# Gated cross-attention and routed self-attention over batches, with layernorm and residuals

A Trainium2 kernel in Tile, and a series of changes to it. Each change is traced through the code, then its result is given.

For each batch the kernel normalises the `NT` row tiles in `xs` and transposes them into `yT`. It then runs cross-attention on the context `ct`, adds the gated projection to `xs`, and repeats the pattern with a normalised-query self-attention whose output is scaled by `gates`. In `attention`, TensorE computes scores and values in PSUM, ScalarE takes the exponentials, VectorE and GpSimd normalise, and the generators `prep1` and `prep2` prepare the next group of heads between the steps of the current one. Row maxima come from bf16 copies of queries and keys and travel by DMA into an extra row of `qa`, so the score matmul itself subtracts them. Tiles come from pools with a fixed number of slots per tag, and the order between engines follows from the recorded reads and writes of each tile.

## The inputs

The reference program's inputs, by name, type and shape:

~~~text
x: float32 [8, 1024, 512]
ctx_768: float32 [8, 1024, 384]
g_xattn: float32 [1]
g_ffn: float32 [1]
L0_xattn_Wq: float32 [512, 512]
L0_xattn_Wk: float32 [384, 512]
L0_xattn_Wv: float32 [384, 512]
L0_xattn_Wo: float32 [512, 512]
L0_xattn_bo: float32 [512]
L0_ffn_Wq: float32 [512, 512]
L0_ffn_bq: float32 [512]
L0_ffn_Wk: float32 [512, 512]
L0_ffn_bk: float32 [512]
L0_ffn_Wv: float32 [512, 512]
L0_ffn_bv: float32 [512]
L0_ffn_Wp: float32 [512, 512]
L0_ffn_bp: float32 [512]
L0_ffn_Wr: float32 [15, 512]
L0_ffn_br: float32 [15]
L0_ffn_Ws: float32 [2, 512]
L0_ffn_bs: float32 [2]
L0_ffn_temperature: float32 [16, 1, 1]
L0_ffn_query_embedding: float32 [16, 1, 32]
~~~

## The kernel

This version passes the check below.

~~~python
import math
from contextlib import ExitStack
import concourse.bass as bass
import concourse.tile as tile
from concourse import mybir
from concourse.bass import ts
from concourse.masks import make_identity
from concourse._compat import with_exitstack
F32 = mybir.dt.float32
BF16 = mybir.dt.bfloat16
AF = mybir.ActivationFunctionType
ALU = mybir.AluOpType
AX = mybir.AxisListType
P = 128
EPS = 1e-5
@with_exitstack
def tile_gated_block(
    ctx: ExitStack,
    tc: tile.TileContext,
    x: bass.AP,
    cT: bass.AP,
    g1: bass.AP,
    g2: bass.AP,
    wq1: bass.AP,
    wk1: bass.AP,
    wv1: bass.AP,
    wo1: bass.AP,
    bo1: bass.AP,
    wq2: bass.AP,
    bq2: bass.AP,
    wk2: bass.AP,
    bk2: bass.AP,
    wv2: bass.AP,
    bv2: bass.AP,
    wp2: bass.AP,
    bp2: bass.AP,
    wr2: bass.AP,
    br2: bass.AP,
    ws2: bass.AP,
    bs2: bass.AP,
    temp: bass.AP,
    qemb: bass.AP,
    out: bass.AP,
):
    nc = tc.nc
    B, N, D = x.shape
    DC = cT.shape[1]
    NT = N // P
    ND = D // P
    NDC = DC // P
    H = 512
    NH = N // H
    HD1, HD2 = 64, 32
    NH1, NH2 = D // HD1, D // HD2
    NS = ws2.shape[1]
    NR = wr2.shape[1]
    NG = NS + NR
    const = ctx.enter_context(tc.tile_pool(name="const", bufs=1))
    xpool = ctx.enter_context(tc.tile_pool(name="xpool", bufs=9))
    big = ctx.enter_context(tc.tile_pool(name="big", bufs=1))
    aug = ctx.enter_context(tc.tile_pool(name="aug", bufs=4))
    work = ctx.enter_context(tc.tile_pool(name="work", bufs=2))
    small = ctx.enter_context(tc.tile_pool(name="small", bufs=1))
    ps_gen = ctx.enter_context(tc.tile_pool(name="ps_gen", bufs=2, space=bass.MemoryType.PSUM))
    ps_sc = ctx.enter_context(tc.tile_pool(name="ps_sc", bufs=2, space=bass.MemoryType.PSUM))
    ps_av = ctx.enter_context(tc.tile_pool(name="ps_av", bufs=2, space=bass.MemoryType.PSUM))
    def load_x(b, t):
        xt = xpool.tile([P, D], F32, tag="x", name=f"x_{b}_{t}")
        nc.sync.dma_start(out=xt, in_=x[b, ts(t, P), :])
        return xt
    def load_ctx(b):
        ct = big.tile([P, NDC, N], F32, tag="ctx", name=f"ctx_{b}")
        nc.sync.dma_start(out=ct, in_=cT[b].rearrange("(c p) n -> p c n", p=P))
        return ct
    def load_w(ap, name):
        k, m = ap.shape
        w = const.tile([P, k // P, m], F32, tag=name, name=name)
        nc.gpsimd.dma_start(out=w, in_=ap.rearrange("(c p) m -> p c m", p=P))
        return w
    xs = [load_x(0, t) for t in range(NT)]
    ct = load_ctx(0)
    wv1_sb = load_w(wv1, "wv1")
    wq1_sb = load_w(wq1, "wq1")
    wk1_sb = load_w(wk1, "wk1")
    wo1_sb = load_w(wo1, "wo1")
    wv2_sb = load_w(wv2, "wv2")
    wq2_sb = load_w(wq2, "wq2")
    wk2_sb = load_w(wk2, "wk2")
    wp2_sb = load_w(wp2, "wp2")
    wg2_sb = const.tile([P, ND, NG], F32, tag="wg2", name="wg2_sb")
    nc.gpsimd.dma_start(out=wg2_sb[:, :, 0:NS], in_=ws2.rearrange("(c p) m -> p c m", p=P))
    nc.gpsimd.dma_start(out=wg2_sb[:, :, NS:NG], in_=wr2.rearrange("(c p) m -> p c m", p=P))
    def load_row(ap, name):
        r = const.tile([P, ap.shape[0]], F32, tag=name, name=name)
        nc.scalar.dma_start(out=r, in_=ap.partition_broadcast(P))
        return r
    bo_b = load_row(bo1, "bo_b")
    bv_b = load_row(bv2, "bv_b")
    bp_b = load_row(bp2, "bp_b")
    bg_b = const.tile([P, NG], F32, tag="bg_b", name="bg_b")
    nc.scalar.dma_start(out=bg_b[:, 0:NS], in_=bs2.partition_broadcast(P))
    nc.scalar.dma_start(out=bg_b[:, NS:NG], in_=br2.partition_broadcast(P))
    tg1 = load_row(g1, "tg1")
    tg2 = load_row(g2, "tg2")
    def load_cols(ap, name):
        c = const.tile([P, ND], F32, tag=name, name=name)
        nc.scalar.dma_start(out=c, in_=ap.rearrange("(c p) -> p c", p=P))
        return c
    bq_c = load_cols(bq2, "bq_c")
    bk_c = load_cols(bk2, "bk_c")
    qe_c = load_cols(qemb, "qe_c")
    sp_c = const.tile([P, ND], F32, tag="sp_c", name="sp_c")
    for j in range(P // HD2):
        nc.scalar.dma_start(
            out=sp_c[ts(j, HD2), :],
            in_=temp.rearrange("(c j) -> j c", j=P // HD2)[j].partition_broadcast(HD2),
        )
    ident = const.tile([P, P], F32, tag="ident", name="ident")
    make_identity(nc, ident)
    eps_t = const.tile([P, 1], F32, tag="eps_t", name="eps_t")
    nc.gpsimd.memset(eps_t, EPS)
    hsum = const.tile([P, P], F32, tag="hsum", name="hsum")
    nc.vector.memset(hsum, 0.0)
    for j in range(P // HD2):
        nc.vector.memset(hsum[ts(j, HD2), ts(j, HD2)], 1.0)
    nc.scalar.activation(tg1, tg1, AF.Tanh)
    nc.scalar.activation(tg2, tg2, AF.Tanh)
    nc.vector.tensor_scalar_mul(bo_b, bo_b, tg1)
    nc.vector.tensor_scalar_mul(bp_b, bp_b, tg2)
    with tc.tile_pool(name="sp", bufs=1) as spp:
        u = spp.tile([P, ND], F32, tag="u", name="sp_u")
        z = spp.tile([P, ND], F32, tag="z", name="sp_z")
        z2 = spp.tile([P, ND], F32, tag="z2", name="sp_z2")
        acc = spp.tile([P, ND], F32, tag="acc", name="sp_acc")
        nc.vector.tensor_scalar_mul(u, sp_c, -1.0)
        nc.vector.tensor_tensor(u, u, sp_c, ALU.min)
        nc.scalar.activation(u, u, AF.Exp)
        nc.vector.tensor_scalar_add(z, u, 2.0)
        nc.vector.reciprocal(z, z)
        nc.vector.tensor_tensor(z, z, u, ALU.mult)
        nc.vector.tensor_tensor(z2, z, z, ALU.mult)
        nc.vector.memset(acc, 1.0 / 19.0)
        for n in range(17, 0, -2):
            nc.vector.tensor_tensor(acc, acc, z2, ALU.mult)
            nc.vector.tensor_scalar_add(acc, acc, 1.0 / n)
        nc.vector.tensor_tensor(acc, acc, z, ALU.mult)
        nc.vector.tensor_scalar(sp_c, sp_c, 0.0, None, ALU.max)
        nc.vector.scalar_tensor_tensor(sp_c, acc, 2.0, sp_c, ALU.mult, ALU.add)
        nc.vector.tensor_scalar_mul(sp_c, sp_c, 1.0 / math.sqrt(HD2))
    def layernorm_T(xt, yT, t, key):
        st = small.tile([P, 6], F32, tag="st", name=f"st_{key}", bufs=2)
        mv = small.tile([P, 2], F32, tag="mv", name=f"mv_{key}", bufs=2)
        nc.vector.bn_stats(st, xt)
        nc.vector.bn_aggr(mv, st)
        rs = small.tile([P, 1], F32, tag="rs", name=f"rs_{key}", bufs=2)
        nc.scalar.activation(rs, mv[:, 1:2], AF.Ln, bias=eps_t)
        nc.scalar.activation(rs, rs, AF.Exp, scale=-0.5)
        xn = work.tile([P, D], F32, tag="wa", name=f"xn_{key}")
        nc.vector.tensor_scalar(xn, xt, mv[:, 0:1], rs, ALU.subtract, ALU.mult)
        pt = ps_gen.tile([P, ND, P], F32, tag="gen", name=f"pt_{key}")
        for c in range(ND):
            nc.tensor.transpose(pt[:, c, :], xn[:, ts(c, P)], ident)
        nc.scalar.copy(yT[:, :, ts(t, P)], pt)
    def project(ps, w, c, src, nk, cols):
        for k in range(nk):
            nc.tensor.matmul(
                ps, lhsT=w[:, k, ts(c, P)], rhs=src[:, k, cols], start=(k == 0), stop=(k == nk - 1)
            )
    def new_v(width, key):
        v = big.tile([P, NT, D // (2 * width), 3, width], F32, tag="v", name=f"v_{key}")
        nc.gpsimd.memset(v[:, :, :, 1, :], 1.0)
        return v
    def v_part(v, t):
        return v[:, t, :, 0:3:2, :]
    def by_pair(ap, width):
        return ap.rearrange("p (a b d) -> p a b d", b=2, d=width)
    def v_lhsT(v, c, head):
        return v[:, c, head // 2, head % 2 : head % 2 + 2, :].rearrange("p b d -> p (b d)")
    def new_aug(key):
        pairs = [
            (
                aug.tile([P, N], F32, tag="qa", name=f"qa_{key}_{i}"),
                aug.tile([P, N], F32, tag="ka", name=f"ka_{key}_{i}"),
            )
            for i in range(2)
        ]
        qb = aug.tile([P, N], BF16, tag="qb", name=f"qb_{key}", bufs=1)
        kb = aug.tile([P, N], BF16, tag="kb", name=f"kb_{key}", bufs=1)
        return pairs, qb, kb
    def maxima(heads, qb, kb, width, key):
        nh = len(heads)
        mx = small.tile([P, nh * NT, NH], F32, tag="mx", name=f"mx_{key}")
        for i in range(nh):
            for c in range(NT):
                for kh in range(NH):
                    ps = ps_gen.tile([P, H], F32, tag="gen", name=f"pm_{key}_{i}_{c}_{kh}")
                    nc.tensor.matmul(
                        ps,
                        lhsT=qb[ts(i, width), ts(c, P)],
                        rhs=kb[ts(i, width), ts(kh, H)],
                        start=True,
                        stop=True,
                    )
                    nc.vector.tensor_reduce(mx[:, i * NT + c, kh : kh + 1], ps, AX.X, ALU.max)
                    yield
        nm = small.tile([P, nh * NT], F32, tag="nm", name=f"nm_{key}")
        nc.vector.tensor_reduce(nm, mx, AX.X, ALU.max, negate=True)
        pr = ps_gen.tile([nh * NT, P], F32, tag="gen", name=f"pr_{key}")
        nc.tensor.transpose(pr, nm, ident)
        rows = small.tile([nh * NT, P], F32, tag="rows", name=f"rows_{key}")
        nc.scalar.copy(rows, pr)
        for i, (qa, ka, r) in enumerate(heads):
            nc.sync.dma_start(
                out=qa[r + width : r + width + 1, :].rearrange("o (c q) -> o c q", c=NT),
                in_=rows[ts(i, NT), :],
            )
        yield
    def prep1(b, c, yT, ct, got):
        pairs, qb, kb = got
        for qa, ka in pairs:
            nc.gpsimd.memset(ka[HD1 : HD1 + 1, :], 1.0)
        for h in range(NH):
            ps = ps_gen.tile([P, H], F32, tag="gen", name=f"pk_{b}_{c}_{h}")
            project(ps, wk1_sb, c, ct, NDC, ts(h, H))
            nc.vector.tensor_copy(kb[:, ts(h, H)], ps)
            for i, (qa, ka) in enumerate(pairs):
                nc.scalar.copy(ka[0:HD1, ts(h, H)], ps[ts(i, HD1), :])
            yield
        for h in range(NH):
            ps = ps_gen.tile([P, H], F32, tag="gen", name=f"pq_{b}_{c}_{h}")
            project(ps, wq1_sb, c, yT, ND, ts(h, H))
            nc.vector.tensor_scalar_mul(qb[:, ts(h, H)], ps, HD1**-0.5)
            for i, (qa, ka) in enumerate(pairs):
                nc.scalar.mul(qa[0:HD1, ts(h, H)], ps[ts(i, HD1), :], HD1**-0.5)
            yield
        yield from maxima([(*p, 0) for p in pairs], qb, kb, HD1, f"1_{b}_{c}")
    def prep2(b, c, yT, got):
        pairs, qb, kb = got
        heads = [(*pairs[j // 2], 64 * (j % 2)) for j in range(4)]
        bk, bq = bk_c[:, c : c + 1], bq_c[:, c : c + 1]
        qe, sp = qe_c[:, c : c + 1], sp_c[:, c : c + 1]
        for qa, ka, r in heads:
            nc.gpsimd.memset(ka[r + HD2 : r + HD2 + 1, :], 1.0)
        for h in range(NH):
            ps = ps_gen.tile([P, H], F32, tag="gen", name=f"pk2_{b}_{c}_{h}")
            project(ps, wk2_sb, c, yT, ND, ts(h, H))
            nc.vector.tensor_scalar(kb[:, ts(h, H)], ps, bk, None, ALU.add)
            for j, (qa, ka, r) in enumerate(heads):
                nc.scalar.activation(
                    ka[r : r + HD2, ts(h, H)], ps[ts(j, HD2), :], AF.Identity, bias=bk[ts(j, HD2)]
                )
            yield
        for h in range(NH):
            ps = ps_gen.tile([P, H], F32, tag="gen", name=f"pq2_{b}_{c}_{h}")
            project(ps, wq2_sb, c, yT, ND, ts(h, H))
            q = work.tile([P, H], F32, tag="wa", name=f"q_{b}_{c}_{h}")
            nc.scalar.activation(q, ps, AF.Identity, bias=bq)
            sq = work.tile([P, H], F32, tag="wb", name=f"sq_{b}_{c}_{h}", bufs=1)
            nc.gpsimd.tensor_tensor(sq, q, q, ALU.mult)
            yield
            pn = ps_gen.tile([P, H], F32, tag="gen", name=f"pn_{b}_{c}_{h}")
            nc.tensor.matmul(pn, lhsT=hsum, rhs=sq, start=True, stop=True)
            nc.scalar.activation(sq, pn, AF.Ln)
            nc.scalar.activation(sq, sq, AF.Exp, scale=-0.5)
            nc.gpsimd.tensor_tensor(q, q, sq, ALU.mult)
            yield
            nc.gpsimd.tensor_scalar(qb[:, ts(h, H)], q, qe, sp, ALU.add, ALU.mult)
            for j, (qa, ka, r) in enumerate(heads):
                nc.vector.tensor_scalar(
                    qa[r : r + HD2, ts(h, H)],
                    q[ts(j, HD2), :],
                    qe[ts(j, HD2)],
                    sp[ts(j, HD2)],
                    ALU.add,
                    ALU.mult,
                )
            yield
        yield from maxima(heads, qb, kb, HD2, f"2_{b}_{c}")
    def attention(kind, b, v, hT, make_prep, first, filler):
        width = HD1 if kind == 1 else HD2
        def pieces(item, s):
            if kind == 1:
                return [(0, HD1 + 1, 2 * s + j, item, 0) for j in range(2)]
            return [(64 * j, HD2 + 1, s, 2 * item + j, 64 * j) for j in range(2)]
        ns = NT // 2 if kind == 1 else NT
        preps, bufs = {0: first[0]}, {0: first[1]}
        todo = [
            (c, h, i, s) for c in range(ND) for h in range(NH) for i in range(2) for s in range(ns)
        ]
        avs, sums, exps = {}, {}, {}
        key = f"{kind}_{b}"
        def score(step):
            c, h, i, s = step
            qa, ka = bufs[c][0][i]
            ps = ps_sc.tile([P, 2, H], F32, tag="sc", name=f"sc_{key}_{c}_{i}_{h}_{s}")
            for j, (r, n, kc, _, _) in enumerate(pieces(2 * c + i, s)):
                nc.tensor.matmul(
                    ps[:, j, :],
                    lhsT=ka[r : r + n, ts(kc, P)],
                    rhs=qa[r : r + n, ts(h, H)],
                    start=True,
                    stop=True,
                )
            e = work.tile([P, 2, H], F32, tag="e", name=f"e_{key}_{c}_{i}_{h}_{s}")
            nc.scalar.activation(e, ps, AF.Exp)
            exps[step] = e
        def value(step):
            c, h, i, s = step
            if s == 0:
                avs[c, i, h] = ps_av.tile([P, H], F32, tag="av", name=f"av_{key}_{c}_{i}_{h}")
            av, e = avs[c, i, h], exps.pop(step)
            for j, (_, _, kc, head, o) in enumerate(pieces(2 * c + i, s)):
                nc.tensor.matmul(
                    av[o : o + 2 * width, :],
                    lhsT=v_lhsT(v, kc, head),
                    rhs=e[:, j, :],
                    start=(kc == 0),
                    stop=(kc == NT - 1),
                )
            if s == ns - 1:
                finish(c, i, h)
        def finish(c, i, h):
            av = avs.pop((c, i, h))
            if i == 0:
                sums[c, h] = work.tile([P, H], F32, tag="s", name=f"s_{key}_{c}_{h}", bufs=1)
            sm = sums[c, h]
            for j in range(1 if kind == 1 else 2):
                odd = (i if kind == 1 else j) * width
                o, l = 64 * j + odd, 64 * j + width - odd
                r = 64 * i + width * j
                nc.vector.tensor_copy(hT[r : r + width, c, ts(h, H)], av[o : o + width, :])
                nc.scalar.copy(sm[r : r + width, :], av[l : l + width, :])
            if i == 1:
                nc.vector.reciprocal(sm, sm)
                nc.gpsimd.tensor_tensor(hT[:, c, ts(h, H)], hT[:, c, ts(h, H)], sm, ALU.mult)
        def run(prep, n):
            for _ in range(n):
                if next(prep, "end") == "end":
                    return
        per_step = {1: 2, 2: 3}[kind]
        for step in filler:
            run(preps[0], 6)
            step()
        run(preps[0], 1000)
        score(todo[0])
        for n, step in enumerate(todo):
            c = step[0]
            if step[1:] == (0, 0, 0) and c + 1 < ND:
                bufs[c + 1] = new_aug(f"{key}_{c + 1}")
                preps[c + 1] = make_prep(c + 1, bufs[c + 1])
            if n + 1 < len(todo):
                if todo[n + 1][0] != c:
                    run(preps[c + 1], 1000)
                score(todo[n + 1])
            if c + 1 < ND:
                run(preps[c + 1], per_step)
            value(step)
    def out_project(ps, hT, w, t):
        for k in range(ND):
            nc.tensor.matmul(
                ps, lhsT=hT[:, k, ts(t, P)], rhs=w[:, k, :], start=(k == 0), stop=(k == ND - 1)
            )
    def gates(b, hT):
        lg = small.tile([P, NT, NG], F32, tag="lg", name=f"lg_{b}")
        m8 = small.tile([P, NT, 8], F32, tag="m8", name=f"m8_{b}")
        for t in range(NT):
            ps = ps_gen.tile([P, NG], F32, tag="gen", name=f"pg_{b}_{t}")
            out_project(ps, hT, wg2_sb, t)
            nc.vector.tensor_tensor(lg[:, t, :], ps, bg_b, ALU.add)
            nc.vector.max(m8[:, t, :], lg[:, t, NS:NG])
        ms = small.tile([P, NT, 1], F32, tag="ms", name=f"ms_{b}")
        nc.vector.tensor_reduce(ms, lg[:, :, 0:NS], AX.X, ALU.max)
        nc.vector.tensor_tensor(
            lg[:, :, 0:NS], lg[:, :, 0:NS], ms.to_broadcast([P, NT, NS]), ALU.subtract
        )
        m1 = m8[:, :, 0:1]
        nc.vector.tensor_tensor(
            lg[:, :, NS:NG], lg[:, :, NS:NG], m1.to_broadcast([P, NT, NR]), ALU.subtract
        )
        top = small.tile([P, NT, 3], F32, tag="top", name=f"top_{b}")
        nc.vector.tensor_tensor(top, m8[:, :, 0:3], m1.to_broadcast([P, NT, 3]), ALU.subtract)
        nc.scalar.activation(lg, lg, AF.Exp)
        nc.scalar.activation(top, top, AF.Exp)
        den = small.tile([P, NT, 2], F32, tag="den", name=f"den_{b}")
        nc.vector.tensor_reduce(den[:, :, 0:1], lg[:, :, 0:NS], AX.X, ALU.add)
        nc.vector.tensor_reduce(den[:, :, 1:2], lg[:, :, NS:NG], AX.X, ALU.add)
        nc.vector.reciprocal(den, den)
        sw = lg[:, :, 0:NS]
        nc.vector.tensor_tensor(sw, sw, den[:, :, 0:1].to_broadcast([P, NT, NS]), ALU.mult)
        rt = small.tile([P, NT, 1], F32, tag="rt", name=f"rt_{b}")
        nc.vector.tensor_reduce(rt, top, AX.X, ALU.add)
        nc.vector.tensor_tensor(rt, rt, den[:, :, 1:2], ALU.mult)
        nc.vector.tensor_tensor(rt, rt, sw[:, :, 1:2], ALU.mult)
        nc.vector.tensor_scalar_mul(rt, rt, 6.0)
        sh = small.tile([P, NT, 1], F32, tag="sh", name=f"sh_{b}")
        nc.vector.tensor_reduce(sh, sw, AX.X, ALU.add)
        nc.vector.tensor_tensor(sh, sh, sw[:, :, 0:1], ALU.mult)
        nc.vector.scalar_tensor_tensor(rt, sh, 2.0, rt, ALU.mult, ALU.add)
        nc.vector.tensor_scalar_mul(rt, rt, tg2)
        return rt
    for b in range(B):
        yT = big.tile([P, ND, N], F32, tag="yT", name=f"y1T_{b}")
        for t in range(NT):
            layernorm_T(xs[t], yT, t, f"1_{b}_{t}")
            nc.gpsimd.tensor_tensor(xs[t], xs[t], bo_b, ALU.add)
        v = new_v(HD1, f"1_{b}")
        def v1_step(t, v=v, ct=ct, b=b):
            ps = ps_gen.tile([P, D], F32, tag="gen", name=f"pv1_{b}_{t}")
            for k in range(NDC):
                nc.tensor.matmul(
                    ps,
                    lhsT=ct[:, k, ts(t, P)],
                    rhs=wv1_sb[:, k, :],
                    start=(k == 0),
                    stop=(k == NDC - 1),
                )
            nc.scalar.copy(v_part(v, t), by_pair(ps, HD1))
        hT = big.tile([P, ND, N], F32, tag="hT", name=f"h1T_{b}")
        got = new_aug(f"1_{b}_0")
        attention(
            1,
            b,
            v,
            hT,
            lambda c, g, b=b, yT=yT, ct=ct: prep1(b, c, yT, ct, g),
            (prep1(b, 0, yT, ct, got), got),
            [lambda t=t: v1_step(t) for t in range(NT)],
        )
        if b + 1 < B:
            ct = load_ctx(b + 1)
        yT = big.tile([P, ND, N], F32, tag="yT", name=f"y2T_{b}")
        for t in range(NT):
            ps = ps_gen.tile([P, D], F32, tag="gen", name=f"po1_{b}_{t}")
            out_project(ps, hT, wo1_sb, t)
            nc.vector.scalar_tensor_tensor(xs[t], ps, tg1, xs[t], ALU.mult, ALU.add)
            layernorm_T(xs[t], yT, t, f"2_{b}_{t}")
            nc.gpsimd.tensor_tensor(xs[t], xs[t], bp_b, ALU.add)
        v = new_v(HD2, f"2_{b}")
        def v2_step(t, v=v, yT=yT, b=b):
            ps = ps_gen.tile([P, D], F32, tag="gen", name=f"pv2_{b}_{t}")
            for k in range(ND):
                nc.tensor.matmul(
                    ps,
                    lhsT=yT[:, k, ts(t, P)],
                    rhs=wv2_sb[:, k, :],
                    start=(k == 0),
                    stop=(k == ND - 1),
                )
            nc.vector.tensor_tensor(
                v_part(v, t), by_pair(ps, HD2), by_pair(bv_b, HD2), ALU.add
            )
        hT = big.tile([P, ND, N], F32, tag="hT", name=f"h2T_{b}")
        got = new_aug(f"2_{b}_0")
        attention(
            2,
            b,
            v,
            hT,
            lambda c, g, b=b, yT=yT: prep2(b, c, yT, g),
            (prep2(b, 0, yT, got), got),
            [lambda t=t: v2_step(t) for t in range(NT)],
        )
        gate = gates(b, hT)
        nxt = []
        for t in range(NT):
            ps = ps_gen.tile([P, D], F32, tag="gen", name=f"po2_{b}_{t}")
            out_project(ps, hT, wp2_sb, t)
            nc.vector.scalar_tensor_tensor(xs[t], ps, gate[:, t, :], xs[t], ALU.mult, ALU.add)
            nc.sync.dma_start(out=out[b, ts(t, P), :], in_=xs[t])
            if b + 1 < B:
                nxt.append(load_x(b + 1, t))
        xs = nxt
_T = {"ctx_768": (0, 2, 1), "L0_ffn_Wq": (1, 0), "L0_ffn_Wk": (1, 0), "L0_ffn_Wv": (1, 0),
      "L0_ffn_Wp": (1, 0), "L0_ffn_Wr": (1, 0), "L0_ffn_Ws": (1, 0)}
_FLAT = ("L0_ffn_temperature", "L0_ffn_query_embedding")
_INS = [
    "x", "ctx_768", "g_xattn", "g_ffn",
    "L0_xattn_Wq", "L0_xattn_Wk", "L0_xattn_Wv", "L0_xattn_Wo", "L0_xattn_bo",
    "L0_ffn_Wq", "L0_ffn_bq", "L0_ffn_Wk", "L0_ffn_bk", "L0_ffn_Wv", "L0_ffn_bv",
    "L0_ffn_Wp", "L0_ffn_bp", "L0_ffn_Wr", "L0_ffn_br", "L0_ffn_Ws", "L0_ffn_bs",
    "L0_ffn_temperature", "L0_ffn_query_embedding",
]
def kernel(**inputs):
    import numpy as _np
    import concourse.bacc as _bacc
    from concourse.bass_utils import run_bass_kernel_spmd as _run
    nc = _bacc.Bacc("TRN2", target_bir_lowering=False, num_devices=1)
    arrays, args = {}, []
    for name in _INS:
        a = _np.asarray(inputs[name])
        if name in _T:
            a = a.transpose(_T[name])
        if name in _FLAT:
            a = a.reshape(-1)
        a = _np.ascontiguousarray(a)
        arrays[f"in_{name}"] = a
        args.append(nc.dram_tensor(f"in_{name}", a.shape, mybir.dt.from_np(a.dtype), kind="ExternalInput").ap())
    shape = tuple(_np.asarray(inputs["x"]).shape)
    args.append(nc.dram_tensor("out_0", shape, F32, kind="ExternalOutput").ap())
    with tile.TileContext(nc) as tc:
        tile_gated_block(tc, *args)
    r = _run(nc, [arrays], core_ids=[0])
    return r.results[0]["out_0"]
~~~

## The check

Each version is built for the chip and then run in the instruction-level simulator with its race detector on. The run must end, and the outputs must be finite and agree with the reference within bounds. A version can fail by a data race (a PSUM bank conflict among them), a semaphore race, a deadlock, NaN or inf, wrong values, a read of memory that it has not written, or a refusal by the build. The simulator fills memory that was never written with NaN and refuses most reads of bytes that still belong to an earlier tile. Tile gives a tile its slot at its first write; tiles of one tag take their slots in the order in which the code first writes them, while other ready work may be reordered; a deadlock over slots is found when the kernel is built.

## Change 1, to the kernel above

~~~diff
--- before.py
+++ after.py
@@ -56,7 +56,7 @@
     NR = wr2.shape[1]
     NG = NS + NR
     const = ctx.enter_context(tc.tile_pool(name="const", bufs=1))
-    xpool = ctx.enter_context(tc.tile_pool(name="xpool", bufs=9))
+    xpool = ctx.enter_context(tc.tile_pool(name="xpool", bufs=8))
     big = ctx.enter_context(tc.tile_pool(name="big", bufs=1))
     aug = ctx.enter_context(tc.tile_pool(name="aug", bufs=4))
     work = ctx.enter_context(tc.tile_pool(name="work", bufs=2))
@@ -147,20 +147,23 @@
         nc.vector.tensor_scalar(sp_c, sp_c, 0.0, None, ALU.max)
         nc.vector.scalar_tensor_tensor(sp_c, acc, 2.0, sp_c, ALU.mult, ALU.add)
         nc.vector.tensor_scalar_mul(sp_c, sp_c, 1.0 / math.sqrt(HD2))
-    def layernorm_T(xt, yT, t, key):
-        st = small.tile([P, 6], F32, tag="st", name=f"st_{key}", bufs=2)
-        mv = small.tile([P, 2], F32, tag="mv", name=f"mv_{key}", bufs=2)
+    def stats(xt, mv, t, key):
+        st = small.tile([P, 6], F32, tag="st", name=f"st_{key}_{t}", bufs=2)
         nc.vector.bn_stats(st, xt)
-        nc.vector.bn_aggr(mv, st)
-        rs = small.tile([P, 1], F32, tag="rs", name=f"rs_{key}", bufs=2)
-        nc.scalar.activation(rs, mv[:, 1:2], AF.Ln, bias=eps_t)
-        nc.scalar.activation(rs, rs, AF.Exp, scale=-0.5)
-        xn = work.tile([P, D], F32, tag="wa", name=f"xn_{key}")
-        nc.vector.tensor_scalar(xn, xt, mv[:, 0:1], rs, ALU.subtract, ALU.mult)
-        pt = ps_gen.tile([P, ND, P], F32, tag="gen", name=f"pt_{key}")
-        for c in range(ND):
-            nc.tensor.transpose(pt[:, c, :], xn[:, ts(c, P)], ident)
-        nc.scalar.copy(yT[:, :, ts(t, P)], pt)
+        nc.vector.bn_aggr(mv[:, t, :], st)
+    def layernorm_T(xs, mv, yT, key):
+        rs = small.tile([P, NT, 1], F32, tag="rs", name=f"rs_{key}")
+        nc.scalar.activation(rs, mv[:, :, 1:2], AF.Sqrt, bias=eps_t)
+        nc.vector.reciprocal(rs, rs)
+        for t in range(NT):
+            xn = work.tile([P, D], F32, tag="wa", name=f"xn_{key}_{t}")
+            nc.vector.tensor_scalar(
+                xn, xs[t], mv[:, t, 0:1], rs[:, t, :], ALU.subtract, ALU.mult
+            )
+            pt = ps_gen.tile([P, ND, P], F32, tag="gen", name=f"pt_{key}_{t}")
+            for c in range(ND):
+                nc.tensor.transpose(pt[:, c, :], xn[:, ts(c, P)], ident)
+            nc.scalar.copy(yT[:, :, ts(t, P)], pt)
     def project(ps, w, c, src, nk, cols):
         for k in range(nk):
             nc.tensor.matmul(
@@ -250,19 +253,24 @@
                     ka[r : r + HD2, ts(h, H)], ps[ts(j, HD2), :], AF.Identity, bias=bk[ts(j, HD2)]
                 )
             yield
+        rn = work.tile([P, NH, H], F32, tag="rn", name=f"rn_{b}_{c}", bufs=1)
+        qs = []
         for h in range(NH):
             ps = ps_gen.tile([P, H], F32, tag="gen", name=f"pq2_{b}_{c}_{h}")
             project(ps, wq2_sb, c, yT, ND, ts(h, H))
             q = work.tile([P, H], F32, tag="wa", name=f"q_{b}_{c}_{h}")
             nc.scalar.activation(q, ps, AF.Identity, bias=bq)
-            sq = work.tile([P, H], F32, tag="wb", name=f"sq_{b}_{c}_{h}", bufs=1)
-            nc.gpsimd.tensor_tensor(sq, q, q, ALU.mult)
-            yield
+            nc.gpsimd.tensor_tensor(rn[:, h, :], q, q, ALU.mult)
+            qs.append(q)
+            yield
+        for h in range(NH):
             pn = ps_gen.tile([P, H], F32, tag="gen", name=f"pn_{b}_{c}_{h}")
-            nc.tensor.matmul(pn, lhsT=hsum, rhs=sq, start=True, stop=True)
-            nc.scalar.activation(sq, pn, AF.Ln)
-            nc.scalar.activation(sq, sq, AF.Exp, scale=-0.5)
-            nc.gpsimd.tensor_tensor(q, q, sq, ALU.mult)
+            nc.tensor.matmul(pn, lhsT=hsum, rhs=rn[:, h, :], start=True, stop=True)
+            nc.vector.reciprocal(rn[:, h, :], pn)
+            yield
+        nc.scalar.activation(rn, rn, AF.Sqrt)
+        for h, q in enumerate(qs):
+            nc.gpsimd.tensor_tensor(q, q, rn[:, h, :], ALU.mult)
             yield
             nc.gpsimd.tensor_scalar(qb[:, ts(h, H)], q, qe, sp, ALU.add, ALU.mult)
             for j, (qa, ka, r) in enumerate(heads):
@@ -400,8 +408,11 @@
         return rt
     for b in range(B):
         yT = big.tile([P, ND, N], F32, tag="yT", name=f"y1T_{b}")
-        for t in range(NT):
-            layernorm_T(xs[t], yT, t, f"1_{b}_{t}")
+        mv = small.tile([P, NT, 2], F32, tag="mv", name=f"mv1_{b}")
+        for t in range(NT):
+            stats(xs[t], mv, t, f"1_{b}")
+        layernorm_T(xs, mv, yT, f"1_{b}")
+        for t in range(NT):
             nc.gpsimd.tensor_tensor(xs[t], xs[t], bo_b, ALU.add)
         v = new_v(HD1, f"1_{b}")
         def v1_step(t, v=v, ct=ct, b=b):
@@ -429,11 +440,14 @@
         if b + 1 < B:
             ct = load_ctx(b + 1)
         yT = big.tile([P, ND, N], F32, tag="yT", name=f"y2T_{b}")
+        mv = small.tile([P, NT, 2], F32, tag="mv", name=f"mv2_{b}")
         for t in range(NT):
             ps = ps_gen.tile([P, D], F32, tag="gen", name=f"po1_{b}_{t}")
             out_project(ps, hT, wo1_sb, t)
             nc.vector.scalar_tensor_tensor(xs[t], ps, tg1, xs[t], ALU.mult, ALU.add)
-            layernorm_T(xs[t], yT, t, f"2_{b}_{t}")
+            stats(xs[t], mv, t, f"2_{b}")
+        layernorm_T(xs, mv, yT, f"2_{b}")
+        for t in range(NT):
             nc.gpsimd.tensor_tensor(xs[t], xs[t], bp_b, ALU.add)
         v = new_v(HD2, f"2_{b}")
         def v2_step(t, v=v, yT=yT, b=b):
~~~

The change batches layernorm statistics per pass, swaps Ln/Exp for reciprocal and Sqrt, splits the query norm in `prep2` into separate loops around `rn`, and cuts `xpool` to eight buffers. Two things are to be checked: whether the `q` tiles held in `qs` fit the two slots of tag `wa` until their last use, and whether each `load_x` for the next batch can obtain a slot of `xpool`.

The kernel keeps all `NT` tiles of `xs` live in nine slots, and its loops over `NH = N // H` must cover every column, so `NT` is 4 or 8 and `NH` is 1 or 2. `qs` holds `NH` tiles of tag `wa`, which has two slots. `xn` belongs to `layernorm_T`, outside `attention`, and `run(preps[c + 1], 1000)` exhausts one `prep2` before the next is made. The last reads of each `q`, by `nc.gpsimd.tensor_scalar` and `nc.vector.tensor_scalar`, precede the next `prep2` in the code, so both slots are released by earlier lines.

In the last loop `nc.sync.dma_start(out=out[b, ts(t, P), :], in_=xs[t])` is the final access to `xs[t]`, and `load_x(b + 1, t)` is the next line that needs a slot of `xpool`. At most eight tiles hold its slots, and each load takes one whose accesses all stand before it. For space, `rn` needs `NH` times 2 KiB; the dropped tag `wb` returns 2 KiB and the ninth `x` slot returns `4 * D` bytes, so with `NH` at most 2 a partition's use grows by less than 2 KiB.

Verdict: it passes the check.

Result: the version passed the check.

## Change 2, to the kernel above

~~~diff
--- before.py
+++ after.py
@@ -56,7 +56,7 @@
     NR = wr2.shape[1]
     NG = NS + NR
     const = ctx.enter_context(tc.tile_pool(name="const", bufs=1))
-    xpool = ctx.enter_context(tc.tile_pool(name="xpool", bufs=9))
+    xpool = ctx.enter_context(tc.tile_pool(name="xpool", bufs=8))
     big = ctx.enter_context(tc.tile_pool(name="big", bufs=1))
     aug = ctx.enter_context(tc.tile_pool(name="aug", bufs=4))
     work = ctx.enter_context(tc.tile_pool(name="work", bufs=2))
~~~

The change lowers the buffer count of `xpool` from nine to eight. Two things are to be checked: whether all tiles of `xs` that are live together within a batch fit in eight slots, and whether each `load_x(b + 1, t)` writes its slot only after the store to `out` has read the tile that held it.

`xs = [load_x(0, t) for t in range(NT)]` fills one tile per row block, and every one stays live until the last loop of the batch. The kernel holds them in nine slots, so `NT` is at most nine. `H` is 512, or four blocks of `P`, and the loops over `NH = N // H` must write every column that `score` reads with `ts(kc, P)`, so `NT` is a multiple of four. That leaves 4 or 8, and eight slots hold a whole batch.

In the last loop, iteration `t` first updates `xs[t]`, then issues `nc.sync.dma_start(out=out[b, ts(t, P), :], in_=xs[t])`, then calls `load_x(b + 1, t)`. The store is the last access to `xs[t]`; later iterations touch only higher indices. A slot is released only after all accesses to its tile, the store's read included, so a load that reuses it waits for that store to complete. With `NT` at 8 the load for `t` needs one slot, and the store that frees it is already issued on the line before. No load depends on a later line, so the loop proceeds.

Verdict: it passes the check.

Result: the version passed the check.

## Change 3, on top of change 1

~~~diff
--- before.py
+++ after.py
@@ -440,7 +440,6 @@
         if b + 1 < B:
             ct = load_ctx(b + 1)
         yT = big.tile([P, ND, N], F32, tag="yT", name=f"y2T_{b}")
-        mv = small.tile([P, NT, 2], F32, tag="mv", name=f"mv2_{b}")
         for t in range(NT):
             ps = ps_gen.tile([P, D], F32, tag="gen", name=f"po1_{b}_{t}")
             out_project(ps, hT, wo1_sb, t)
~~~

The change removes the second `mv` allocation, so the second layernorm of each batch writes its statistics into the tile named `mv1_{b}`. Two things are to be checked: whether the second round of `stats` overwrites `mv` only after the first `layernorm_T` has read it, and whether every `mv[:, t, :]` holds the new statistics before the second `layernorm_T` reads it.

Within a batch one tile `mv1_{b}` now serves both rounds. The first `layernorm_T` reads it through `nc.scalar.activation(rs, mv[:, :, 1:2], AF.Sqrt, bias=eps_t)` on ScalarE and through `mv[:, t, 0:1]` in `NT` VectorE instructions. All of these stand in the code before the second round's `nc.vector.bn_aggr(mv[:, t, :], st)`. They are accesses to the same tile, so each is a recorded write-after-read dependency, and the second round overwrites only statistics already consumed.

The second round calls `stats(xs[t], mv, t, f"2_{b}")` for every `t` from 0 to `NT - 1`, and each call writes both columns of `mv[:, t, :]`, so no old entry survives. `layernorm_T(xs, mv, yT, f"2_{b}")` follows that loop, and its reads depend on those writes. The Trainium skill's page "VectorE: DVE Perf Modes" says the drain alone does not make a same-engine read safe; here the recorded dependency supplies the wait. Tag `mv` has one slot, and `mv1_{b + 1}` takes it after the second `layernorm_T` of batch `b`, whose lines all come earlier.

Verdict: it passes the check.

Result: the version passed the check.
